# A change to a kernel

A Trainium2 kernel in raw Bass. Each change is traced through the code before it is run; then its result is given, and at the end why.

## The inputs

From the reference program:

~~~python
kernel_name = 'mk_vit_tower_cls_d2_tok_img1024_r4_f31f1c'
~~~

The reference program's inputs, by name, type and shape:

~~~text
x: float32 [16, 3, 96, 96]
cls_tok: float32 [1, 1, 256]
L0_tok_ln1_g: float32 [768]
L0_tok_ln1_b: float32 [768]
L0_tok_W_proj: float32 [768, 256]
L0_tok_b_proj: float32 [256]
L0_tok_ln2_g: float32 [256]
L0_tok_ln2_b: float32 [256]
L0_tok_cls_token: float32 [1, 1, 256]
L0_tok_pos_emb: float32 [1, 37, 256]
L0_attn_ln_gamma: float32 [256]
L0_attn_ln_beta: float32 [256]
L0_attn_W_qkv: float32 [256, 768]
L0_attn_b_qkv: float32 [768]
L0_attn_W_proj: float32 [256, 256]
L0_attn_b_proj: float32 [256]
L0_ffn_gate_w: float32 [8, 256]
L0_ffn_lb_bias: float32 [8]
L0_ffn_w1: float32 [8, 256, 256]
L0_ffn_w2: float32 [8, 256, 256]
L0_ffn_cfc: float32 [256, 256]
L0_ffn_cproj: float32 [256, 256]
L1_attn_Wq: float32 [256, 256]
L1_attn_bq: float32 [256]
L1_attn_Wk: float32 [256, 256]
L1_attn_bk: float32 [256]
L1_attn_Wv: float32 [256, 256]
L1_attn_bv: float32 [256]
L1_attn_Wo: float32 [256, 256]
L1_attn_bo: float32 [256]
L1_ffn_wg: float32 [256, 8]
L1_ffn_W1: float32 [8, 256, 1024]
L1_ffn_b1: float32 [8, 1024]
L1_ffn_W2: float32 [8, 1024, 256]
L1_ffn_b2: float32 [8, 256]
~~~

## The kernel

This version passes the check below. Parts that the changes do not touch are left out, as marked.

~~~python
import concourse.bass as bass
from concourse import mybir
from contextlib import ExitStack
from math import ceil
ALU = mybir.AluOpType
ACT = mybir.ActivationFunctionType
AX_X = mybir.AxisListType.X
F32 = mybir.dt.float32
F32R = mybir.dt.float32r
BF16 = mybir.dt.bfloat16
U32 = mybir.dt.uint32
P = 128
B = 16
T = 38
N = B * T
NT = 5
NP = NT * P
HALF = N // 2
D = 256
KC = D // P
PD = 768
PC = PD // P
H = 16
DH = D // H
HM = P // DH
NPAIR = B // 2
SLOT = 64
E = 8
CAP = int(N / E * 1.25) + 1
FF = 1024
FC = FF // P
SCALE = float(DH) ** -0.5
EPS = 1e-5
TOK_GROUPS = ((0, 2), (2, 4), (4, 5))
RING = 3
COLS = {}
_at = 0
for _name, _n in (("ln1_g", PC), ("ln1_b", PC), ("lng", KC), ("lnb", KC),
# ... lines 39 to 42 left out
NCOLS = _at
ROWS = {}
# ... lines 45 to 48 left out
NROWS = _at
def vit_kernel(nc, patches, scale_tok, shift_a, shift_b, w_patch, w_qkv, w_out, gate, w_moe, w_attn1, wg, w1, w2,
               cols, rows, b2_rows, iota_slots, ident, band, spread, upper, out):
    with ExitStack() as ctx:
        def sb(name, shape, dt=F32):
            return ctx.enter_context(nc.sbuf_tensor(name, shape, dt))
        def sem(name):
            return ctx.enter_context(nc.semaphore(name))
        def part(whole, at, shape, dt=F32):
            n = 1
            for x in shape:
                n *= x
            words = n // 2 if dt == BF16 else n
            ap = whole[:, at:at + words]
            if dt == BF16:
                ap = ap.bitcast(BF16)
            names = "abcd"[:len(shape)]
            spec = f"p ({' '.join(names)}) -> p {' '.join(names)}"
            return ap.rearrange(spec, **dict(zip(names, shape))), at + words
        ps = ctx.enter_context(nc.psum_tensor("ps", [P, 8, 512], F32))
        col = sb("col", [P, NCOLS])
        row = sb("row", [P, NROWS])
        idn = sb("idn", [P, P])
        bandm = sb("bandm", [T, HM * T], BF16)
        spreadm = sb("spreadm", [T, P], BF16)
        upperm = sb("upperm", [P, 2, P], BF16)
        onesm = sb("onesm", [P, P])
        neghalf = sb("neghalf", [P, NT])
        wo0 = sb("wo0", [P, KC, D])
        gatew = sb("gatew", [P, KC, E])
        wgw = sb("wgw", [P, KC, E])
        wat1 = sb("wat1", [P, KC, 4 * D])
        weights = sb("weights", [P, RING * (KC * FF + FC * D)])
        wmoe, _ = part(weights, 0, [E + 1, 2 * KC, D])
        fw1, at = part(weights, 0, [RING, KC, FF])
        fw2, at = part(weights, at, [RING, FC, D])
        early = sb("early", [P, PC * D + KC * 3 * D])
        wz, at = part(early, 0, [PC, D])
        wqkv0, _ = part(early, at, [KC, 3 * D])
        b2r, at = part(early, 0, [E, D])
        iota, _ = part(early, at, [E * CAP])
        values = sb("values", [P, B * HM * 2 * DH])
        vbd, _ = part(values, 0, [B, HM, 2 * DH])
# ... lines 92 to 94 left out
        zt = sb("zt", [P, NT, D])
        h = sb("h", [P, NT, D])
        hb = sb("hb", [P, NT, D])
        xn = sb("xn", [P, NT, D])
        xT = sb("xT", [P, KC, NP])
# ... lines 100 to 102 left out
        st = sb("st", [P, NT, 2, 6])
        mv = sb("mv", [P, NT, 2])
        ve = sb("ve", [P, NT])
        rstd = sb("rstd", [P, NT])
        sd = sb("sd", [P, 2, H, T])
        pe_ = sb("pe_", [P, 4, H, SLOT])
# ... lines 109 to 111 left out
        pT = sb("pT", [P, 2, HM, 2, T])
# ... lines 113 to 128 left out
        with ExitStack() as stage:
            tok, ztr, gsc, sha, shb = (stage.enter_context(nc.sbuf_tensor(n, [P, *x], F32)) for n, x in (
                ("tok", (NT, PD)), ("ztr", (PC, NP)), ("gsc", (NT, D)), ("sha", (NT, D)), ("shb", (NT, D))))
        with ExitStack() as stage:
            kbd = stage.enter_context(nc.sbuf_tensor("kbd", [P, KC, HM, N], F32))
        with ExitStack() as stage:
            xh, xl, w1h, w1l, w2h, w2l, hh, hl = (
                stage.enter_context(nc.sbuf_tensor(n, [P, *x], F32R)) for n, x in (
                    ("xh", (KC, NP)), ("xl", (KC, NP)), ("w1h", (2, KC, D)), ("w1l", (2, KC, D)),
                    ("w2h", (2, KC, D)), ("w2l", (2, KC, D)), ("hh", (2, KC, N)), ("hl", (2, KC, N))))
        with ExitStack() as stage:
            selT = stage.enter_context(nc.sbuf_tensor("selT", [CAP, E, NP], F32R))
            with ExitStack() as inner:
                th, tl, sel = (inner.enter_context(nc.sbuf_tensor(n, [P, *x], F32R)) for n, x in (
                    ("th", (NT, D)), ("tl", (NT, D)), ("sel", (NT, E * CAP))))
            with ExitStack() as inner:
                yh, yl = (inner.enter_context(nc.sbuf_tensor(n, [CAP, E, D], F32R)) for n in ("yh", "yl"))
        def c_(name, i=0, n=1):
            return col[:, COLS[name][0] + i:COLS[name][0] + i + n]
        def r_(name):
            return row[:, ROWS[name][0]:ROWS[name][1]]
        ld_tok = [sem(f"ld_tok{t}") for t in range(NT)]
        ld = {n: sem("ld_" + n) for n in ("col", "row", "b2", "iota", "idn", "masks", "wz", "tokc", "wqkv0", "wo0",
                                          "gate", "wat1")}
        ld_moe = [sem(f"ld_moe{e}") for e in range(E + 1)]
        ld_f = [sem(f"ld_f{r}") for r in range(RING)]
        consts = sem("consts")
        dve = sem("dve")
        var_ready = sem("var_ready")
        rstd_ready = sem("rstd_ready")
        pn_ready = sem("pn_ready")
        ztr_ps = sem("ztr_ps")
        ztr_ready = sem("ztr_ready")
        z_ps = sem("z_ps")
# ... lines 163 to 165 left out
        xn_ready = sem("xn_ready")
        xT_ps = sem("xT_ps")
        xT_ready = sem("xT_ready")
        xl_ready = sem("xl_ready")
        qk_ps = sem("qk_ps")
        kT_ready = sem("kT_ready")
        qT_ready = sem("qT_ready")
# ... lines 173 to 181 left out
        pT_ps = sem("pT_ps")
        pT_ready = sem("pT_ready")
        o_ps = sem("o_ps")
        oT_ready = sem("oT_ready")
        proj_ps = sem("proj_ps")
        lg_ps = sem("lg_ps")
# ... lines 188 to 199 left out
        th_ready = sem("th_ready")
        tl_ready = sem("tl_ready")
# ... lines 202 to 210 left out
        fh_ps = sem("fh_ps")
# ... lines 212 to 217 left out
        res_ready = sem("res_ready")
        stored = sem("stored")
        Y_BANKS = ((0, 1), (2, 3), (4,))
        half_slots = E * CAP // 2
        def expert(n):
            return (n - 1) % (E + 1)
        block = ctx.enter_context(nc.Block())
        @block.sync
        def _(sp):
            def load(dst, src, s):
                sp.dma_start(dst, src).then_inc(s, 16)
            for t in range(2):
                load(tok[:, t, :], patches[:, t, :], ld_tok[t])
            load(idn[:], ident, ld["idn"])
            load(col[:], cols, ld["col"])
            for t in range(2, NT):
                load(tok[:, t, :], patches[:, t, :], ld_tok[t])
            load(wz[:], w_patch, ld["wz"])
            load(row[:], rows, ld["row"])
            load(sha[:], shift_a, ld["tokc"])
            load(shb[:], shift_b, ld["tokc"])
            load(gsc[:], scale_tok, ld["tokc"])
            load(wqkv0[:], w_qkv, ld["wqkv0"])
            load(bandm[:], band, ld["masks"])
            load(spreadm[:], spread, ld["masks"])
            load(upperm[:], upper, ld["masks"])
            load(wo0[:], w_out, ld["wo0"])
            load(gatew[:], gate, ld["gate"])
            load(wgw[:], wg, ld["gate"])
            for n in range(E + 1):
                load(wmoe[:, expert(n)], w_moe[:, expert(n)], ld_moe[expert(n)])
            load(wat1[:], w_attn1, ld["wat1"])
            sp.wait_ge(w1l_ready, E + 1)
            sp.wait_ge(w2l_ready, E + 1)
            load(iota[:], iota_slots, ld["iota"])
            load(b2r[:], b2_rows, ld["b2"])
            for e in range(E):
                if e >= RING:
                    sp.wait_ge(fy_ps, e - RING + 1)
                load(fw1[:, e % RING], w1[:, e], ld_f[e % RING])
                load(fw2[:, e % RING], w2[:, e], ld_f[e % RING])
            for t in range(NT):
                n = min(P, N - t * P)
                sp.wait_ge(res_ready, t + 1)
                sp.dma_start(out[t * P:t * P + n, :], res[0:n, t, :]).then_inc(stored, 16)
            sp.wait_ge(stored, 16 * NT)
        @block.gpsimd
        def _(gp):
            gp.memset(neghalf[:], -0.5).then_inc(consts, 1)
            gp.wait_ge(consts, 1)
            n_rstd = [0]
            def rstd_step(t):
                n_rstd[0] += 1
                gp.wait_ge(var_ready, n_rstd[0])
                gp.tensor_tensor(rstd[:, t:t + 1], ve[:, t:t + 1], neghalf[:, t:t + 1], ALU.pow)\
                  .then_inc(rstd_ready, 1)
            for t in range(NT):
                rstd_step(t)
            gp.memset(qT[:, :, N:NP], 0.0).then_inc(consts, 1)
            gp.memset(oT[:, :, N:NP], 0.0).then_inc(consts, 1)
            gp.wait_ge(ld["tokc"], 48)
            for t in range(NT):
                gp.tensor_tensor(shb[:, t, :], sha[:, t, :], shb[:, t, :], ALU.add).then_inc(shift_ready, 1)
            for step in range(NT + 2):
                for lag in (2, 1, 0):
                    if 0 <= step - lag < NT:
                        rstd_step(step - lag)
            gp.memset(vbd[:], 0.0).then_inc(consts, 1)
            gp.memset(pe_[:], 0.0).then_inc(consts, 1)
            gp.memset(onesm[:], 1.0).then_inc(consts, 1)
            def add_bias(name, n):
                gp.wait_ge(h_ready, NT * n)
                for t in range(NT):
                    gp.tensor_tensor(hb[:, t, :], h[:, t, :], r_(name), ALU.add).then_inc(hb_ready, 1)
            def attention(layer):
                for m in range(KC):
                    gp.wait_ge(kT_ready, 4 * layer + 3 + m)
                    for hh_ in range(HM // 2, HM):
                        ins = gp.tensor_scalar(kbd[:, m, hh_, :], kT[:, m, :], c_("head", hh_), 1.0,
                                               ALU.mult, ALU.mult)
                    ins.then_inc(kbd_pool, 1)
                for p in range(NPAIR):
                    gp.wait_ge(rs_ready, layer * NPAIR + p + 1)
                    w = pe_[:, p % 4, :, 0:T]
                    gp.tensor_tensor(w, w, ri[:, p % 2, :].unsqueeze(2).broadcast_to([P, H, T]), ALU.mult)\
                      .then_inc(pn, 1)
            def low_part(n, k, dst, high_, high_ready, ready):
                gp.wait_ge(high_ready, n + 1)
                gp.tensor_tensor(dst[:, n % 2], wmoe[:, expert(n), k * KC:(k + 1) * KC, :],
                                 high_[:, n % 2].bitcast(F32), ALU.subtract).then_inc(ready, 1)
# ... lines 308 to 322 left out
            attention(1)
            for t in range(NT):
                rstd_step(t)
        @block.scalar
        def _(sc):
            sc.wait_ge(ld["col"], 16)
            for g, (a, b) in enumerate(TOK_GROUPS):
                for i in range(PC // 2):
                    j = g * (PC // 2) + i
# ... lines 332 to 337 left out
            def bank_of_group(g):
                a, b = TOK_GROUPS[g]
                return ps[:, g, 0:KC * (b - a) * P].rearrange("p (c n) -> p c n", c=KC)
            n_xT = [0]
            def xT_evict(kind):
                for g, (a, b) in enumerate(TOK_GROUPS):
                    n_xT[0] += 1
                    sc.wait_ge(xT_ps, n_xT[0])
                    src = bank_of_group(g)
                    if kind == "affine":
                        for c in range(KC):
                            ins = sc.activation(xT[:, c, a * P:b * P], src[:, c, :], ACT.Identity,
                                                scale=c_("lng", c), bias=c_("lnb", c))
                    else:
                        ins = sc.activation((xT if kind == "whole" else xh)[:, :, a * P:b * P], src, ACT.Copy)
                    ins.then_inc(xT_ready, 1)
            def attention(layer):
                xT_evict("whole" if layer else "affine")
                for i, (dst, name, ready) in enumerate(((kT, "bk", kT_ready), (qT, "bq", qT_ready))):
                    for half in range(2):
                        for m in range(KC):
                            n = 4 * i + 2 * half + m
                            sc.wait_ge(qk_ps, 8 * layer + n + 1)
                            sc.activation(dst[:, m, half * HALF:(half + 1) * HALF], ps[:, n, 0:HALF],
                                          ACT.Identity, bias=c_(f"{name}{layer}", m)).then_inc(ready, 1)
                for i in range(NPAIR + 4):
                    n = layer * NPAIR + i
                    if i < NPAIR:
                        sc.wait_ge(s_shifted, n + 1)
                        if i >= 4:
                            sc.wait_ge(pT_ps, n - 4 + 1)
                        elif layer == 0:
                            sc.wait_ge(consts, 6)
                        sc.activation(pe_[:, i % 4, :, 0:T], sd[:, i % 2], ACT.Exp, scale=SCALE)\
                          .then_inc(exp_ready, 1)
                    if i == 1:
                        for g in range(4):
                            sc.wait_ge(v_ps, 4 * layer + g + 1)
                            for par in range(2):
                                q = slice(par * SLOT, (par + 1) * SLOT)
                                src = ps[q, g, :].rearrange("p (b h d) -> p b h d", b=4, h=HM)
                                sc.copy(vbd[q, 4 * g:4 * g + 4, :, par * DH:(par + 1) * DH], src)\
                                  .then_inc(vbd_ready, 1)
                    if 3 <= i < NPAIR + 3:
                        sc.wait_ge(pT_ps, n - 3 + 1)
                        if i - 3 >= 2:
                            sc.wait_ge(o_ps, n - 3 - 1)
                        src = ps[:, 0:2, :].rearrange("p k (h b s) -> p (k h) b s", h=4, b=2)
                        sc.copy(pT[:, (i - 3) % 2], src[:, :, :, 0:T]).then_inc(pT_ready, 1)
                    if i >= 4:
                        p = i - 4
                        sc.wait_ge(o_ps, n - 4 + 1)
                        for m in range(KC):
                            ins = sc.activation(oT[:, m, p * 2 * T:(p + 1) * 2 * T],
                                                ps[:, 2 + p % 2, m * 2 * T:(m + 1) * 2 * T], ACT.Identity,
                                                bias=c_(f"bv{layer}", m))
                        ins.then_inc(oT_ready, 1)
            def high_part(n, k, dst, used, ready):
                if n == 0 or k == 0 and n == 1:
                    pass
                else:
                    sc.wait_ge(*used)
                sc.wait_ge(ld_moe[expert(n)], 16)
                sc.activation(dst[:, n % 2], wmoe[:, expert(n), k * KC:(k + 1) * KC, :], ACT.Copy).then_inc(ready, 1)
            attention(0)
            high_part(0, 0, w1h, None, w1h_ready)
            high_part(1, 0, w1h, None, w1h_ready)
            high_part(0, 1, w2h, None, w2h_ready)
            xT_evict("high")
            for n in range(E + 1):
                for m in range(KC):
                    sc.wait_ge(hid_ps, 2 * n + m + 1)
# ... lines 410 to 425 left out
            xT_evict("whole")
            sc.wait_ge(xn_ready, 4 * NT)
            sc.activation(th[:], xn[:], ACT.Copy).then_inc(th_ready, 1)
            sc.wait_ge(lg_ready, 2)
            sc.activation(sg[:], ga[:], ACT.Exp).then_inc(ex_ready, 1)
            for j in range(4):
                sc.wait_ge(xg_ps, j + 1)
                s = j // 2
                sc.copy(xg[:, j % 2, s * half_slots:(s + 1) * half_slots], ps[:, j, 0:half_slots])\
# ... lines 435 to 438 left out
            def high_y(e):
                sc.wait_ge(yt_ready, e + 1)
                sc.activation(yh[:, e, :], yt[0:CAP, e % 2, :], ACT.Copy).then_inc(yh_ready, 1)
# ... lines 442 to 454 left out
        def _(v):
            own = [0]
            def mark(ins):
                own[0] += 1
                ins.then_inc(dve, 1)
            def settle():
                v.wait_ge(dve, own[0])
            def done(ins):
                mark(ins)
                settle()
            n_rstd = [0]
            def next_rstd():
                n_rstd[0] += 1
                v.wait_ge(rstd_ready, n_rstd[0])
            def stats(src, t):
                settle()
                done(v.bn_stats(st[:, t, 0, :], src[:, t, :]))
                done(v.bn_aggr(mv[:, t, :], st[:, t, 0, :]))
                v.tensor_scalar(ve[:, t:t + 1], mv[:, t, 1:2], EPS, None, ALU.add).then_inc(var_ready, 1)
            def centre(dst, src, t):
                next_rstd()
                return v.tensor_scalar(dst[:, t, :], src[:, t, :], mv[:, t, 0:1], rstd[:, t:t + 1],
                                       ALU.subtract, ALU.mult)
            def patch_stats(t):
                v.wait_ge(ld_tok[t], 16)
                for k in range(2):
                    mark(v.bn_stats(st[:, t, k, :], tok[:, t, k * (PD // 2):(k + 1) * (PD // 2)]))
                settle()
                done(v.bn_aggr(mv[:, t, :], st[:, t].rearrange("p k s -> p (k s)")))
                v.tensor_scalar(ve[:, t:t + 1], mv[:, t, 1:2], EPS, None, ALU.add).then_inc(var_ready, 1)
            patch_stats(0)
            for t in range(NT):
                if t + 1 < NT:
                    patch_stats(t + 1)
                centre(tok, tok, t).then_inc(pn_ready, 1)
            v.wait_ge(ld["row"], 16)
            v.wait_ge(pn_ready, NT)
            for step in range(NT + 3):
                t = step - 3
                if 0 <= t < NT:
                    centre(xn, xn, t).then_inc(xn_ready, 1)
                t = step - 2
                if 0 <= t < NT:
                    mark(centre(xn, h, t))
                    stats(xn, t)
                t = step - 1
                if 0 <= t < NT:
                    if t == 0:
                        v.wait_ge(ld["tokc"], 48)
                    done(v.scalar_tensor_tensor(out=zt[:, t, :], in0=zt[:, t, :], scalar=mv[:, t, 0:1],
                                                in1=gsc[:, t, :], op0=ALU.subtract, op1=ALU.mult))
                    next_rstd()
                    v.wait_ge(shift_ready, t + 1)
                    v.scalar_tensor_tensor(out=h[:, t, :], in0=zt[:, t, :], scalar=rstd[:, t:t + 1],
                                           in1=shb[:, t, :], op0=ALU.mult, op1=ALU.add).then_inc(h_ready, 1)
                    v.wait_ge(h_ready, t + 1)
                    stats(h, t)
                t = step
                if t < NT:
                    v.wait_ge(z_ps, t + 1)
                    mark(v.tensor_tensor(zt[:, t, :], ps[:, (4, 5, 6, 7, 3)[t], 0:D], r_("bz"), ALU.add))
                    stats(zt, t)
            def attention(layer):
                for m in range(KC):
                    v.wait_ge(kT_ready, 4 * layer + 3 + m)
                    for hh_ in range(HM // 2):
                        ins = v.tensor_scalar(kbd[:, m, hh_, :], kT[:, m, :], c_("head", hh_), None, ALU.mult)
                    ins.then_inc(kbd_dve, 1)
                for i in range(NPAIR + 1):
                    if i < NPAIR:
                        n = layer * NPAIR + i
                        v.wait_ge(s_ps, n + 1)
                        s = ps[:, 4 + 2 * (i % 2):6 + 2 * (i % 2), 0:HM * T].rearrange("p m (h k) -> p m h k", h=HM)
                        done(v.tensor_reduce(mx[:, i % 2, :].rearrange("p (m h) -> p m h", m=KC), s, AX_X, ALU.max))
                        if i >= 2:
                            v.wait_ge(exp_ready, n - 1)
                        mb = mx[:, i % 2, :].rearrange("p (m h) -> p m h", m=KC).unsqueeze(3)
                        v.tensor_tensor(sd[:, i % 2].rearrange("p (m h) k -> p m h k", m=KC), s,
                                        mb.broadcast_to([P, KC, HM, T]), ALU.subtract).then_inc(s_shifted, 1)
                    if i >= 1:
                        p = i - 1
                        v.wait_ge(exp_ready, layer * NPAIR + p + 1)
                        done(v.tensor_reduce(rs[:, p % 2, :], pe_[:, p % 4, :, 0:T], AX_X, ALU.add))
                        if p >= 2:
                            v.wait_ge(pn, layer * NPAIR + p - 1)
                        v.reciprocal(ri[:, p % 2, :], rs[:, p % 2, :]).then_inc(rs_ready, 1)
                for step in range(NT + 1):
                    t = step
                    if t < NT:
                        v.wait_ge(proj_ps, layer * NT + t + 1)
                        v.wait_ge(hb_ready, layer * NT + t + 1)
                        mark(v.tensor_tensor(h[:, t, :], ps[:, (4, 5, 6, 7, 3)[t], 0:D], hb[:, t, :], ALU.add))
                        stats(h, t)
                    if step:
                        centre(xn, h, step - 1).then_inc(xn_ready, 1)
            attention(0)
            for g, (a, b) in enumerate(TOK_GROUPS):
                v.wait_ge(xT_ready, len(TOK_GROUPS) + g + 1)
                src = ps[:, g, 0:KC * (b - a) * P].rearrange("p (c n) -> p c n", c=KC)
                v.tensor_tensor(xl[:, :, a * P:b * P], src, xh[:, :, a * P:b * P].bitcast(F32), ALU.subtract)\
                 .then_inc(xl_ready, 1)
            bc = [P, NT, E]
            it = r_("iota").unsqueeze(1).broadcast_to(bc)
            def choices(x):
                for t in range(NT):
                    mark(v.max(m8[:, t, :], x[:, t, :]))
                settle()
                for t in range(NT):
                    mark(v.max_index(i8[:, t, :], m8[:, t, :], x[:, t, :]))
# ... lines 564 to 580 left out
            def squares(n):
                for m in range(KC):
                    v.wait_ge(relu_ready, 2 * n + m + 1)
                    done(v.tensor_tensor(hsq[:, m], rl[:, m], rl[:, m], ALU.mult))
                    v.wait_ge(hh_ready, 2 * n + m + 1)
                    if n >= 2 and m == 0:
                        v.wait_ge(y_ps, 3 * (n - 1))
                    v.tensor_tensor(hl[:, n % 2, m, :].rearrange("p (a b) -> p a b", a=2), hsq[:, m],
                                    hh[:, n % 2, m, :].rearrange("p (a b) -> p a b", a=2).bitcast(F32),
                                    ALU.subtract).then_inc(hl_ready, 1)
            def add_expert(n):
                for k, tiles in enumerate(Y_BANKS):
# ... lines 593 to 595 left out
                    for t in tiles:
# ... lines 597 to 603 left out
                        if n == E:
                            ins.then_inc(h_ready, 1)
                            v.wait_ge(h_ready, NT + t + 1)
                            stats(h, t)
                            if t:
                                centre(xn, h, t - 1).then_inc(xn_ready, 1)
                        elif t == tiles[-1]:
                            ins.then_inc(y_used, 1)
# ... lines 612 to 626 left out
            v.tensor_tensor(ohb[:], it, i8f[:, :, 0:1].broadcast_to(bc), ALU.is_equal).then_inc(oh_ready, 1)
            v.tensor_tensor(ga[:], lg[:], m8[:, :, 0:1].broadcast_to(bc), ALU.subtract).then_inc(lg_ready, 1)
            done(v.tensor_scalar(s5[:, 3, :], i8f[:, :, 0], float(CAP), -1.0, ALU.mult, ALU.add))
            v.wait_ge(th_ready, 1)
            v.tensor_tensor(tl[:], xn[:], th[:].bitcast(F32), ALU.subtract).then_inc(tl_ready, 1)
            v.wait_ge(cum_ps, 1)
            v.wait_ge(oh_ready, 1)
            done(v.tensor_tensor(gb[:], ps[:, 5, 0:NT * E].rearrange("p (t e) -> p t e", e=E), ohb[:], ALU.mult))
# ... lines 635 to 664 left out
        def _(pe):
            def product(out_ap, terms):
                for i, (w, x) in enumerate(terms):
                    ins = pe.matmul(out_ap, w, x, start=(i == 0), stop=(i == len(terms) - 1), skip_group_check=True)
                return ins
            def split_terms(w_parts, x_parts):
                (wh, wl), (xh_, xl_) = w_parts, x_parts
                return [(wh, xh_), (wh, xl_), (wl, xh_)]
            pe.wait_ge(ld["idn"], 16)
            for g, (a, b) in enumerate(TOK_GROUPS):
                pe.wait_ge(pn_ready, b)
                w = (b - a) * P
                for i in range(PC // 2):
                    j = g * (PC // 2) + i
                    if j >= 3:
                        pe.wait_ge(ztr_ready, j - 2)
                    for c in (2 * i, 2 * i + 1):
                        for t in range(a, b):
                            ins = pe.transpose(ps[:, j % 3, (c % 2) * w + (t - a) * P:(c % 2) * w + (t - a + 1) * P],
                                               tok[:, t, c * P:(c + 1) * P], idn[:])
                    ins.then_inc(ztr_ps, 1)
                if g == 0:
                    pe.wait_ge(ld["wz"], 16)
                pe.wait_ge(ztr_ready, 3 * (g + 1))
                for t in range(a, b):
                    product(ps[:, (4, 5, 6, 7, 3)[t], 0:D],
                            [(ztr[:, c, t * P:(t + 1) * P], wz[:, c, :]) for c in range(PC)]).then_inc(z_ps, 1)
            n_xn = [0]
            def xT_make():
                for g, (a, b) in enumerate(TOK_GROUPS):
                    pe.wait_ge(xn_ready, n_xn[0] * NT + b)
                    w = (b - a) * P
                    for c in range(KC):
                        for t in range(a, b):
                            ins = pe.transpose(ps[:, g, c * w + (t - a) * P:c * w + (t - a + 1) * P],
                                               xn[:, t, c * P:(c + 1) * P], idn[:])
                    ins.then_inc(xT_ps, 1)
                n_xn[0] += 1
            def xT_whole():
                pe.wait_ge(xT_ready, len(TOK_GROUPS) * n_xn[0])
            def attention(layer, w, wo, w_in, wo_in):
                xT_make()
# ... lines 707 to 771 left out
                for t in range(NT):
                    pairs = min(NPAIR, ceil((t + 1) * P / (2 * T)))
                    if t == NT - 1:
                        pairs = NPAIR
                    pe.wait_ge(oT_ready, layer * NPAIR + pairs)
                    product(ps[:, (4, 5, 6, 7, 3)[t], 0:D],
                            [(oT[:, k, t * P:(t + 1) * P], wo[:, k, :]) for k in range(KC)]).then_inc(proj_ps, 1)
            attention(0, wqkv0, wo0, ld["wqkv0"], ld["wo0"])
            xT_make()
            pe.wait_ge(ld["gate"], 32)
            def hidden(n):
                pe.wait_ge(w1h_ready, n + 1)
                pe.wait_ge(w1l_ready, n + 1)
                for m in range(KC):
                    if n:
                        pe.wait_ge(relu_ready, 2 * n - 1 + m)
                    else:
                        pe.wait_ge(xl_ready, len(TOK_GROUPS))
                    for half in range(2):
                        cs = slice(half * HALF, (half + 1) * HALF)
                        ins = product(ps[:, 2 * m + half, 0:HALF],
                                      [x for k in range(KC) for x in split_terms(
                                          (w1h[:, n % 2, k, m * P:(m + 1) * P], w1l[:, n % 2, k, m * P:(m + 1) * P]),
                                          (xh[:, k, cs], xl[:, k, cs]))])
                    ins.then_inc(hid_ps, 1)
            def outputs(n):
                pe.wait_ge(w2h_ready, n + 1)
                pe.wait_ge(w2l_ready, n + 1)
                pe.wait_ge(hl_ready, 2 * n + 2)
                for k, tiles in enumerate(Y_BANKS):
                    if n:
                        pe.wait_ge(y_used, 3 * (n - 1) + k + 1)
                    for t in tiles:
                        m = min(P, N - t * P)
                        ts = slice(t * P, t * P + m)
                        ins = product(ps[0:m, 5 + k, (t % 2) * D:(t % 2 + 1) * D],
                                      [x for c in range(KC) for x in split_terms(
                                          (hh[:, n % 2, c, ts], hl[:, n % 2, c, ts]),
                                          (w2h[:, n % 2, c, :], w2l[:, n % 2, c, :]))])
                    ins.then_inc(y_ps, 1)
            hidden(0)
            for t in range(NT):
                ins = product(ps[:, 4, t * E:(t + 1) * E],
                              [(x[:, k, t * P:(t + 1) * P].bitcast(F32), gatew[:, k, :])
                               for k in range(KC) for x in (xh, xl)])
            ins.then_inc(lg_ps, 1)
            for n in range(E + 1):
                if n < E:
                    hidden(n + 1)
                outputs(n)
            attention(1, wat1, wat1[:, :, 3 * D:4 * D], ld["wat1"], ld["wat1"])
            xT_make()
            xT_whole()
            for t in range(NT):
                ins = product(ps[:, 4, t * E:(t + 1) * E],
                              [(xT[:, k, t * P:(t + 1) * P], wgw[:, k, :]) for k in range(KC)])
            ins.then_inc(lg_ps, 1)
            pe.wait_ge(oh_ready, 1)
            for t in range(NT):
                ins = product(ps[:, 5, t * E:(t + 1) * E],
# ... lines 832 to 849 left out
                if t >= 3:
                    ins.then_inc(slotb_ps, 1)
            def up(e):
                pe.wait_ge(ld_f[e % RING], 32 * (e // RING + 1))
                pe.wait_ge(xg_ready, 2 if e == 0 else 4)
                if e >= 2:
                    pe.wait_ge(gelu_ready, 2 * (e - 1))
                for q in range(2):
                    for f in range(4 * q, 4 * q + 4):
                        ins = product(ps[:, 2 * (e % 2) + q, (f % 4) * CAP:(f % 4 + 1) * CAP],
                                      [(fw1[:, e % RING, k, f * P:(f + 1) * P], xg[:, k, e * CAP:(e + 1) * CAP])
                                       for k in range(KC)])
                    ins.then_inc(fh_ps, 1)
            def down(e):
                pe.wait_ge(gelu_ready, 2 * e + 2)
                if e >= 2:
                    pe.wait_ge(yt_ready, e - 1)
                product(ps[0:CAP, 4 + e % 2, 0:D],
                        [(hT[:, e % 2, f, :], fw2[:, e % RING, f, :]) for f in range(FC)]).then_inc(fy_ps, 1)
# ... lines 869 to 879 left out
def layouts(x, cls_tok, L0_tok_ln1_g, L0_tok_ln1_b, L0_tok_W_proj, L0_tok_b_proj, L0_tok_ln2_g, L0_tok_ln2_b,
# ... lines 881 to 887 left out
    def by_token(a):
        a = np.concatenate([a.reshape(N, -1), np.zeros((NP - N, a.shape[-1]), f32)])
        return np.ascontiguousarray(a.reshape(NT, P, -1).transpose(1, 0, 2))
    def by_row(w):
        return np.ascontiguousarray(w.reshape(-1, P, w.shape[-1]).transpose(1, 0, 2))
    def by_col(a):
        return a.reshape(-1, P).T
    def odd_even(w):
        return w.reshape(w.shape[0], H // 2, 2, DH).transpose(0, 2, 1, 3).reshape(w.shape[0], D)
# ... lines 897 to 899 left out
    scale_tok = wide.copy()
    scale_tok[:, 2:] = L0_tok_ln2_g
    shift_a = wide.copy()
    shift_a[:, 0] = cls_tok[0, 0]
    shift_a[:, 1:] = L0_tok_pos_emb[0]
    shift_b = wide.copy()
# ... lines 906 to 911 left out
    w1 = np.ascontiguousarray(L1_ffn_W1.reshape(E, KC, P, FF).transpose(2, 0, 1, 3))
    w2 = np.ascontiguousarray(L1_ffn_W2.reshape(E, FC, P, D).transpose(2, 0, 1, 3))
# ... lines 914 to 922 left out
    band = np.tile(np.where(near, 0.0, -1e30).astype(f32), (1, HM))
# ... lines 924 to 938 left out
def kernel(**inputs):
# ... lines 940 to 945 left out
    args = [nc.dram_tensor(name, a.shape, mb.dt.from_np(a.dtype), kind="ExternalInput").ap()
            for name, a in arrays.items()]
    result = nc.dram_tensor("out_0", (N, D), mb.dt.float32, kind="ExternalOutput").ap()
# ... lines 949 to 952 left out
~~~

## The check

Each version is built for the chip and then run in the instruction-level simulator with its race detector on. The run must end, and the outputs must be finite and agree with the reference within bounds. A version can fail by a data race, a semaphore race, a deadlock, NaN or inf, wrong values, a read of memory that it has not written, or a refusal by the build. The simulator fills memory that was never written with NaN and refuses most reads of bytes that still belong to an earlier tile.

## Change 1, to the kernel above

~~~diff
--- before.py
+++ after.py
@@ -32,6 +32,7 @@
 SCALE = float(DH) ** -0.5
 EPS = 1e-5
 TOK_GROUPS = ((0, 2), (2, 4), (4, 5))
+WARM = (30, 0, 0, 0)
 RING = 3
 COLS = {}
 _at = 0
@@ -74,6 +75,7 @@
         upperm = sb("upperm", [P, 2, P], BF16)
         onesm = sb("onesm", [P, P])
         neghalf = sb("neghalf", [P, NT])
+        first_use = sb("first_use", [P, 2])
         wo0 = sb("wo0", [P, KC, D])
         gatew = sb("gatew", [P, KC, E])
         wgw = sb("wgw", [P, KC, E])
@@ -148,10 +150,11 @@
         def r_(name):
             return row[:, ROWS[name][0]:ROWS[name][1]]
         ld_tok = [sem(f"ld_tok{t}") for t in range(NT)]
-        ld = {n: sem("ld_" + n) for n in ("col", "row", "b2", "iota", "idn", "masks", "wz", "tokc", "wqkv0", "wo0",
+        ld = {n: sem("ld_" + n) for n in ("col", "row", "b2", "iota", "idn", "masks", "wz", "gsc", "shift", "wqkv0", "wo0",
                                           "gate", "wat1")}
         ld_moe = [sem(f"ld_moe{e}") for e in range(E + 1)]
-        ld_f = [sem(f"ld_f{r}") for r in range(RING)]
+        ld_f1 = [sem(f"ld_f1_{r}") for r in range(RING)]
+        ld_f2 = [sem(f"ld_f2_{r}") for r in range(RING)]
         consts = sem("consts")
         dve = sem("dve")
         var_ready = sem("var_ready")
@@ -218,6 +221,7 @@
         res_ready = sem("res_ready")
         stored = sem("stored")
         Y_BANKS = ((0, 1), (2, 3), (4,))
+        Z_BANKS = (4, 5, 6, 7, 3)
         half_slots = E * CAP // 2
         def expert(n):
             return (n - 1) % (E + 1)
@@ -234,9 +238,9 @@
                 load(tok[:, t, :], patches[:, t, :], ld_tok[t])
             load(wz[:], w_patch, ld["wz"])
             load(row[:], rows, ld["row"])
-            load(sha[:], shift_a, ld["tokc"])
-            load(shb[:], shift_b, ld["tokc"])
-            load(gsc[:], scale_tok, ld["tokc"])
+            load(gsc[:], scale_tok, ld["gsc"])
+            load(sha[:], shift_a, ld["shift"])
+            load(shb[:], shift_b, ld["shift"])
             load(wqkv0[:], w_qkv, ld["wqkv0"])
             load(bandm[:], band, ld["masks"])
             load(spreadm[:], spread, ld["masks"])
@@ -253,9 +257,11 @@
             load(b2r[:], b2_rows, ld["b2"])
             for e in range(E):
                 if e >= RING:
+                    sp.wait_ge(fh_ps, 2 * (e - RING + 1))
+                load(fw1[:, e % RING], w1[:, e], ld_f1[e % RING])
+                if e >= RING:
                     sp.wait_ge(fy_ps, e - RING + 1)
-                load(fw1[:, e % RING], w1[:, e], ld_f[e % RING])
-                load(fw2[:, e % RING], w2[:, e], ld_f[e % RING])
+                load(fw2[:, e % RING], w2[:, e], ld_f2[e % RING])
             for t in range(NT):
                 n = min(P, N - t * P)
                 sp.wait_ge(res_ready, t + 1)
@@ -264,6 +270,8 @@
         @block.gpsimd
         def _(gp):
             gp.memset(neghalf[:], -0.5).then_inc(consts, 1)
+            gp.memset(onesm[:], 1.0).then_inc(consts, 1)
+            gp.memset(vbd[:], 0.0).then_inc(consts, 1)
             gp.wait_ge(consts, 1)
             n_rstd = [0]
             def rstd_step(t):
@@ -275,16 +283,14 @@
                 rstd_step(t)
             gp.memset(qT[:, :, N:NP], 0.0).then_inc(consts, 1)
             gp.memset(oT[:, :, N:NP], 0.0).then_inc(consts, 1)
-            gp.wait_ge(ld["tokc"], 48)
+            gp.memset(pe_[:], 0.0).then_inc(consts, 1)
+            gp.wait_ge(ld["shift"], 32)
             for t in range(NT):
                 gp.tensor_tensor(shb[:, t, :], sha[:, t, :], shb[:, t, :], ALU.add).then_inc(shift_ready, 1)
-            for step in range(NT + 2):
-                for lag in (2, 1, 0):
+            for step in range(NT + 1):
+                for lag in (1, 0):
                     if 0 <= step - lag < NT:
                         rstd_step(step - lag)
-            gp.memset(vbd[:], 0.0).then_inc(consts, 1)
-            gp.memset(pe_[:], 0.0).then_inc(consts, 1)
-            gp.memset(onesm[:], 1.0).then_inc(consts, 1)
             def add_bias(name, n):
                 gp.wait_ge(h_ready, NT * n)
                 for t in range(NT):
@@ -323,8 +329,12 @@
             attention(1)
             for t in range(NT):
                 rstd_step(t)
+            gp.wait_ge(th_ready, 1)
+            gp.tensor_tensor(tl[:], xn[:], th[:].bitcast(F32), ALU.subtract).then_inc(tl_ready, 1)
         @block.scalar
         def _(sc):
+            sc.wait_ge(consts, 1)
+            sc.activation(first_use[:, 0:1], neghalf[:, 0:1], ACT.Exp)
             sc.wait_ge(ld["col"], 16)
             for g, (a, b) in enumerate(TOK_GROUPS):
                 for i in range(PC // 2):
@@ -349,7 +359,9 @@
                             ins = sc.activation(xT[:, c, a * P:b * P], src[:, c, :], ACT.Identity,
                                                 scale=c_("lng", c), bias=c_("lnb", c))
                     else:
-                        ins = sc.activation((xT if kind == "whole" else xh)[:, :, a * P:b * P], src, ACT.Copy)
+                        if kind == "split":
+                            sc.activation(xh[:, :, a * P:b * P], src, ACT.Copy)
+                        ins = sc.activation(xT[:, :, a * P:b * P], src, ACT.Copy)
                     ins.then_inc(xT_ready, 1)
             def attention(layer):
                 xT_evict("whole" if layer else "affine")
@@ -362,6 +374,12 @@
                                           ACT.Identity, bias=c_(f"{name}{layer}", m)).then_inc(ready, 1)
                 for i in range(NPAIR + 4):
                     n = layer * NPAIR + i
+                    if 3 <= i < NPAIR + 3:
+                        sc.wait_ge(pT_ps, n - 3 + 1)
+                        if i - 3 >= 2:
+                            sc.wait_ge(o_ps, n - 3 - 1)
+                        src = ps[:, 0:2, :].rearrange("p k (h b s) -> p (k h) b s", h=4, b=2)
+                        sc.copy(pT[:, (i - 3) % 2], src[:, :, :, 0:T]).then_inc(pT_ready, 1)
                     if i < NPAIR:
                         sc.wait_ge(s_shifted, n + 1)
                         if i >= 4:
@@ -378,12 +396,6 @@
                                 src = ps[q, g, :].rearrange("p (b h d) -> p b h d", b=4, h=HM)
                                 sc.copy(vbd[q, 4 * g:4 * g + 4, :, par * DH:(par + 1) * DH], src)\
                                   .then_inc(vbd_ready, 1)
-                    if 3 <= i < NPAIR + 3:
-                        sc.wait_ge(pT_ps, n - 3 + 1)
-                        if i - 3 >= 2:
-                            sc.wait_ge(o_ps, n - 3 - 1)
-                        src = ps[:, 0:2, :].rearrange("p k (h b s) -> p (k h) b s", h=4, b=2)
-                        sc.copy(pT[:, (i - 3) % 2], src[:, :, :, 0:T]).then_inc(pT_ready, 1)
                     if i >= 4:
                         p = i - 4
                         sc.wait_ge(o_ps, n - 4 + 1)
@@ -403,7 +415,7 @@
             high_part(0, 0, w1h, None, w1h_ready)
             high_part(1, 0, w1h, None, w1h_ready)
             high_part(0, 1, w2h, None, w2h_ready)
-            xT_evict("high")
+            xT_evict("split")
             for n in range(E + 1):
                 for m in range(KC):
                     sc.wait_ge(hid_ps, 2 * n + m + 1)
@@ -428,6 +440,7 @@
             sc.activation(th[:], xn[:], ACT.Copy).then_inc(th_ready, 1)
             sc.wait_ge(lg_ready, 2)
             sc.activation(sg[:], ga[:], ACT.Exp).then_inc(ex_ready, 1)
+            sc.activation(first_use[:, 1:2], neghalf[:, 0:1], ACT.Gelu)
             for j in range(4):
                 sc.wait_ge(xg_ps, j + 1)
                 s = j // 2
@@ -466,11 +479,12 @@
             def next_rstd():
                 n_rstd[0] += 1
                 v.wait_ge(rstd_ready, n_rstd[0])
-            def stats(src, t):
+            def stats(src, t, twice=False):
                 settle()
-                done(v.bn_stats(st[:, t, 0, :], src[:, t, :]))
+                done(v.bn_stats(st[:, t, 0, :], src))
                 done(v.bn_aggr(mv[:, t, :], st[:, t, 0, :]))
-                v.tensor_scalar(ve[:, t:t + 1], mv[:, t, 1:2], EPS, None, ALU.add).then_inc(var_ready, 1)
+                a, b = (1.0 + EPS, EPS * EPS) if twice else (1.0, EPS)
+                v.tensor_scalar(ve[:, t:t + 1], mv[:, t, 1:2], a, b, ALU.mult, ALU.add).then_inc(var_ready, 1)
             def centre(dst, src, t):
                 next_rstd()
                 return v.tensor_scalar(dst[:, t, :], src[:, t, :], mv[:, t, 0:1], rstd[:, t:t + 1],
@@ -487,33 +501,25 @@
                 if t + 1 < NT:
                     patch_stats(t + 1)
                 centre(tok, tok, t).then_inc(pn_ready, 1)
-            v.wait_ge(ld["row"], 16)
-            v.wait_ge(pn_ready, NT)
-            for step in range(NT + 3):
-                t = step - 3
-                if 0 <= t < NT:
-                    centre(xn, xn, t).then_inc(xn_ready, 1)
+            v.wait_ge(ld["gsc"], 16)
+            for step in range(NT + 2):
                 t = step - 2
                 if 0 <= t < NT:
-                    mark(centre(xn, h, t))
-                    stats(xn, t)
+                    centre(xn, h, t).then_inc(xn_ready, 1)
                 t = step - 1
                 if 0 <= t < NT:
-                    if t == 0:
-                        v.wait_ge(ld["tokc"], 48)
-                    done(v.scalar_tensor_tensor(out=zt[:, t, :], in0=zt[:, t, :], scalar=mv[:, t, 0:1],
+                    done(v.scalar_tensor_tensor(out=zt[:, t, :], in0=ps[:, Z_BANKS[t], 0:D], scalar=mv[:, t, 0:1],
                                                 in1=gsc[:, t, :], op0=ALU.subtract, op1=ALU.mult))
                     next_rstd()
                     v.wait_ge(shift_ready, t + 1)
                     v.scalar_tensor_tensor(out=h[:, t, :], in0=zt[:, t, :], scalar=rstd[:, t:t + 1],
                                            in1=shb[:, t, :], op0=ALU.mult, op1=ALU.add).then_inc(h_ready, 1)
                     v.wait_ge(h_ready, t + 1)
-                    stats(h, t)
+                    stats(h[:, t, :], t, twice=True)
                 t = step
                 if t < NT:
                     v.wait_ge(z_ps, t + 1)
-                    mark(v.tensor_tensor(zt[:, t, :], ps[:, (4, 5, 6, 7, 3)[t], 0:D], r_("bz"), ALU.add))
-                    stats(zt, t)
+                    stats(ps[:, Z_BANKS[t], 0:D], t)
             def attention(layer):
                 for m in range(KC):
                     v.wait_ge(kT_ready, 4 * layer + 3 + m)
@@ -543,15 +549,15 @@
                     if t < NT:
                         v.wait_ge(proj_ps, layer * NT + t + 1)
                         v.wait_ge(hb_ready, layer * NT + t + 1)
-                        mark(v.tensor_tensor(h[:, t, :], ps[:, (4, 5, 6, 7, 3)[t], 0:D], hb[:, t, :], ALU.add))
-                        stats(h, t)
+                        mark(v.tensor_tensor(h[:, t, :], ps[:, Z_BANKS[t], 0:D], hb[:, t, :], ALU.add))
+                        stats(h[:, t, :], t)
                     if step:
                         centre(xn, h, step - 1).then_inc(xn_ready, 1)
             attention(0)
             for g, (a, b) in enumerate(TOK_GROUPS):
                 v.wait_ge(xT_ready, len(TOK_GROUPS) + g + 1)
-                src = ps[:, g, 0:KC * (b - a) * P].rearrange("p (c n) -> p c n", c=KC)
-                v.tensor_tensor(xl[:, :, a * P:b * P], src, xh[:, :, a * P:b * P].bitcast(F32), ALU.subtract)\
+                v.tensor_tensor(xl[:, :, a * P:b * P], xT[:, :, a * P:b * P], xh[:, :, a * P:b * P].bitcast(F32),
+                                ALU.subtract)\
                  .then_inc(xl_ready, 1)
             bc = [P, NT, E]
             it = r_("iota").unsqueeze(1).broadcast_to(bc)
@@ -604,7 +610,7 @@
                         if n == E:
                             ins.then_inc(h_ready, 1)
                             v.wait_ge(h_ready, NT + t + 1)
-                            stats(h, t)
+                            stats(h[:, t, :], t)
                             if t:
                                 centre(xn, h, t - 1).then_inc(xn_ready, 1)
                         elif t == tiles[-1]:
@@ -627,8 +633,6 @@
             v.tensor_tensor(ohb[:], it, i8f[:, :, 0:1].broadcast_to(bc), ALU.is_equal).then_inc(oh_ready, 1)
             v.tensor_tensor(ga[:], lg[:], m8[:, :, 0:1].broadcast_to(bc), ALU.subtract).then_inc(lg_ready, 1)
             done(v.tensor_scalar(s5[:, 3, :], i8f[:, :, 0], float(CAP), -1.0, ALU.mult, ALU.add))
-            v.wait_ge(th_ready, 1)
-            v.tensor_tensor(tl[:], xn[:], th[:].bitcast(F32), ALU.subtract).then_inc(tl_ready, 1)
             v.wait_ge(cum_ps, 1)
             v.wait_ge(oh_ready, 1)
             done(v.tensor_tensor(gb[:], ps[:, 5, 0:NT * E].rearrange("p (t e) -> p t e", e=E), ohb[:], ALU.mult))
@@ -670,27 +674,51 @@
             def split_terms(w_parts, x_parts):
                 (wh, wl), (xh_, xl_) = w_parts, x_parts
                 return [(wh, xh_), (wh, xl_), (wl, xh_)]
+            def keep_warm(n, bank, col_):
+                for _ in range(n):
+                    pe.matmul(ps[:, bank, col_:col_ + P], onesm[:], onesm[:], start=True, stop=True,
+                              skip_group_check=True)
+            pe.wait_ge(consts, 2)
+            keep_warm(WARM[0], 0, 0)
             pe.wait_ge(ld["idn"], 16)
-            for g, (a, b) in enumerate(TOK_GROUPS):
-                pe.wait_ge(pn_ready, b)
-                w = (b - a) * P
-                for i in range(PC // 2):
-                    j = g * (PC // 2) + i
-                    if j >= 3:
-                        pe.wait_ge(ztr_ready, j - 2)
+            steps = [(g, i) for g in range(len(TOK_GROUPS)) for i in range(PC // 2)]
+            for j in range(len(steps) + 3):
+                if j >= 3:
+                    g, i = steps[j - 3]
+                    a, b = TOK_GROUPS[g]
+                    if i == 0:
+                        pe.wait_ge(ld["row"], 16)
+                        for t in range(a, b):
+                            pe.matmul(ps[:, Z_BANKS[t], 0:D], onesm[0:1, :], r_("bz")[0:1, :], start=True, stop=False,
+                                      skip_group_check=True)
+                    pe.wait_ge(ld["wz"], 16)
+                    pe.wait_ge(ztr_ready, j - 2)
+                    for t in range(a, b):
+                        for c in (2 * i, 2 * i + 1):
+                            ins = pe.matmul(ps[:, Z_BANKS[t], 0:D], ztr[:, c, t * P:(t + 1) * P], wz[:, c, :],
+                                            start=False, stop=(c == PC - 1), skip_group_check=True)
+                        if i == PC // 2 - 1:
+                            ins.then_inc(z_ps, 1)
+                if j < len(steps):
+                    g, i = steps[j]
+                    a, b = TOK_GROUPS[g]
+                    pe.wait_ge(pn_ready, b)
+                    w = (b - a) * P
                     for c in (2 * i, 2 * i + 1):
                         for t in range(a, b):
                             ins = pe.transpose(ps[:, j % 3, (c % 2) * w + (t - a) * P:(c % 2) * w + (t - a + 1) * P],
                                                tok[:, t, c * P:(c + 1) * P], idn[:])
                     ins.then_inc(ztr_ps, 1)
-                if g == 0:
-                    pe.wait_ge(ld["wz"], 16)
-                pe.wait_ge(ztr_ready, 3 * (g + 1))
-                for t in range(a, b):
-                    product(ps[:, (4, 5, 6, 7, 3)[t], 0:D],
-                            [(ztr[:, c, t * P:(t + 1) * P], wz[:, c, :]) for c in range(PC)]).then_inc(z_ps, 1)
             n_xn = [0]
-            def xT_make():
+            def logits(g, w):
+                pe.wait_ge(ld["gate"], 32)
+                pe.wait_ge(xT_ready, len(TOK_GROUPS) * n_xn[0] + g + 1)
+                for t in range(*TOK_GROUPS[g]):
+                    ins = product(ps[:, 4, t * E:(t + 1) * E],
+                                  [(xT[:, k, t * P:(t + 1) * P], w[:, k, :]) for k in range(KC)])
+                if t == NT - 1:
+                    ins.then_inc(lg_ps, 1)
+            def xT_make(gate_w=None):
                 for g, (a, b) in enumerate(TOK_GROUPS):
                     pe.wait_ge(xn_ready, n_xn[0] * NT + b)
                     w = (b - a) * P
@@ -699,6 +727,10 @@
                             ins = pe.transpose(ps[:, g, c * w + (t - a) * P:c * w + (t - a + 1) * P],
                                                xn[:, t, c * P:(c + 1) * P], idn[:])
                     ins.then_inc(xT_ps, 1)
+                    if gate_w is not None and g:
+                        logits(g - 1, gate_w)
+                if gate_w is not None:
+                    logits(len(TOK_GROUPS) - 1, gate_w)
                 n_xn[0] += 1
             def xT_whole():
                 pe.wait_ge(xT_ready, len(TOK_GROUPS) * n_xn[0])
@@ -774,11 +806,10 @@
                     if t == NT - 1:
                         pairs = NPAIR
                     pe.wait_ge(oT_ready, layer * NPAIR + pairs)
-                    product(ps[:, (4, 5, 6, 7, 3)[t], 0:D],
+                    product(ps[:, Z_BANKS[t], 0:D],
                             [(oT[:, k, t * P:(t + 1) * P], wo[:, k, :]) for k in range(KC)]).then_inc(proj_ps, 1)
             attention(0, wqkv0, wo0, ld["wqkv0"], ld["wo0"])
-            xT_make()
-            pe.wait_ge(ld["gate"], 32)
+            xT_make(gatew)
             def hidden(n):
                 pe.wait_ge(w1h_ready, n + 1)
                 pe.wait_ge(w1l_ready, n + 1)
@@ -810,22 +841,12 @@
                                           (w2h[:, n % 2, c, :], w2l[:, n % 2, c, :]))])
                     ins.then_inc(y_ps, 1)
             hidden(0)
-            for t in range(NT):
-                ins = product(ps[:, 4, t * E:(t + 1) * E],
-                              [(x[:, k, t * P:(t + 1) * P].bitcast(F32), gatew[:, k, :])
-                               for k in range(KC) for x in (xh, xl)])
-            ins.then_inc(lg_ps, 1)
             for n in range(E + 1):
                 if n < E:
                     hidden(n + 1)
                 outputs(n)
             attention(1, wat1, wat1[:, :, 3 * D:4 * D], ld["wat1"], ld["wat1"])
-            xT_make()
-            xT_whole()
-            for t in range(NT):
-                ins = product(ps[:, 4, t * E:(t + 1) * E],
-                              [(xT[:, k, t * P:(t + 1) * P], wgw[:, k, :]) for k in range(KC)])
-            ins.then_inc(lg_ps, 1)
+            xT_make(wgw)
             pe.wait_ge(oh_ready, 1)
             for t in range(NT):
                 ins = product(ps[:, 5, t * E:(t + 1) * E],
@@ -850,7 +871,7 @@
                 if t >= 3:
                     ins.then_inc(slotb_ps, 1)
             def up(e):
-                pe.wait_ge(ld_f[e % RING], 32 * (e // RING + 1))
+                pe.wait_ge(ld_f1[e % RING], 16 * (e // RING + 1))
                 pe.wait_ge(xg_ready, 2 if e == 0 else 4)
                 if e >= 2:
                     pe.wait_ge(gelu_ready, 2 * (e - 1))
@@ -861,6 +882,7 @@
                                        for k in range(KC)])
                     ins.then_inc(fh_ps, 1)
             def down(e):
+                pe.wait_ge(ld_f2[e % RING], 16 * (e // RING + 1))
                 pe.wait_ge(gelu_ready, 2 * e + 2)
                 if e >= 2:
                     pe.wait_ge(yt_ready, e - 1)
~~~

### Trace

1. The diff in order.
- `WARM`, `first_use` [P,2]: a constant, and 8 bytes per partition.
- `ld["tokc"]` becomes `ld["gsc"]` and `ld["shift"]`; `ld_f` becomes `ld_f1`, `ld_f2`; `Z_BANKS` names (4,5,6,7,3).
- SP: gsc is loaded first; the fw1 load waits on `fh_ps`, fw2 on `fy_ps`.
- GpSimd: the onesm, vbd and pe_ memsets move up; the rstd loop has two lags; `tl` arrives from DVE.
- ACT: two dummy activations; evict kind "split" writes xh and xT; the pT copy moves before Exp.
- DVE: `stats` takes an AP and `twice`; the embedding reads z from PSUM; xl reads xT; `tl` and its wait go.
- PE: warm matmuls, z accumulated step by step with a bias matmul, gate logits inside `xT_make`, split FFN waits.

2. `consts`. The order was neghalf, qT, oT, vbd, pe_, onesm; it is now neghalf 1, onesm 2, vbd 3, qT 4, oT 5, pe_ 6. GpSimd's `wait_ge(consts, 1)` now follows three increments: could another meet it? All come from one queue, which the Trainium skill's PSUM page calls strict FIFO, and the cores take each instruction in turn, so the first completion is neghalf's. Core k also reads only the neghalf partitions it wrote. ACT's first wait (1) covers neghalf, PE's 2 covers onesm, and ACT's 6 still covers everything.

3. A hidden wait on an old `consts` value in the partly omitted attention code? All six memsets precede the shift adds on GpSimd. `shift_ready` gates h, h gates xn, and PE waits on `xn_ready`. So attention on PE starts after them whatever value is used. Early vbd: `values` has other views in omitted lines; no printed embedding instruction names one.

4. Token loads. DVE waits gsc 16 (one DMA); GpSimd waits shift 32 (two DMAs, the full total). DVE reads shb only after `shift_ready`. These are full counts with no partial wait.

5. PE embedding loop: 9 steps, j = 0..11. At j=3, step 0: bias into banks 4 and 5 with `start=True`, then wait `ztr_ready` 1, c=0,1 with `start=False`. At j=5, step 2: `ztr_ready` 3, c=4,5, `z_ps` per tile. At j=11, step 8: `ztr_ready` 9, tile 4 in bank 3. Step k needs eviction k+1 = j-2, which matches. The same wait frees bank j%3 for the transposes of step j. Does a transpose clear bits of an open group? Transposes use banks 0-2, groups 3-7, and the zero region is one bank. The bias writes all 128 partitions and columns 0:256, so every accumulated element is set. K=1 operands both start at partition 0, and row is waited for with 16. Warm matmuls write bank 0, later overwritten by PE alone.

6. Removed `wait_ge(ld["row"], 16)` on DVE. PE waits for row, then `z_ps` reaches DVE, and `h_ready` reaches GpSimd's `r_(name)`. Both readers stay covered.
Removed `wait_ge(pn_ready, NT)`: it ordered mv reuse after `centre(tok, ...)`. `z_ps` 1 comes at j=5, after PE's waits reached `pn_ready` 4; `z_ps` 5 comes after 5. The reuse stays ordered.

7. rstd order. DVE's var order is z0, h0, z1, h1, ..., h4. GpSimd: step 0 gives tile 0; step 1 lag 1 gives 0 then 1; step 5 gives 4. DVE consumes z0 at step 1, h0 then z1 at step 2, h4 at step 6. Ten on both sides. In a step mv[:,t] is used by the z product before `stats(h[:, t, :], ...)` overwrites it, and `h_ready` is awaited between.

8. The `twice` algebra: y=(h-m)/sqrt(v+e), var y = v/(v+e), so the second division gives (h-m)/sqrt(v+e(v+e)) = 1/sqrt(v(1+e)+e²). The code has a=1+EPS, b=EPS², in op order mult, add. Exact up to rounding. `xn_ready` still rises NT per phase, so `4 * NT` holds.

9. DVE reading PSUM: bn_stats has one PSUM input; `scalar_tensor_tensor` has one PSUM tensor and gsc in SBUF. Both legal. Each z bank is complete at `z_ps` t+1, while PE works on other banks. PE's qk writes to these banks come after all five xn, hence after these reads.

10. pT copy before Exp at iteration i: it waits `pT_ps` for pair i-3. Does that need exp(i)? Pair i-3 needs rs(i-3), which DVE does after `s_shifted` of i-2, needing only older exps; GpSimd's multiply follows. Scores i+1 need `s_shifted` i-1, and i+3 needs exp(i-1); only i+4 needs exp(i). The o products ahead need pT(i-4) and oT(i-6), already done at i-1 and i-2. At i=3 the v copies of i=1 are past; at i=8..10 there is no Exp. The PE body is left out; no printed dependency closes a cycle.

11. "split" evict: per group ACT writes xh, then xT, incrementing on xT; ACT is FIFO, so `xT_ready` covers both. DVE computes xT-xh after counts 4, 5, 6, and PE's hidden waits `xl_ready` 3. Old xT readers were PE's qkv, ordered by `xT_ps`. The later "whole" overwrite follows PE work that waited on `xl_ready`.

12. `logits`: `n_xn` increments after the calls. For gatew n_xn=1: waits 4, 5, 6; for wgw n_xn=3: waits 10, 11, 12. Both match `n_xT`. logits(0) writes bank 4: was proj tile 0 read? Group 1 first waited `xn_ready` up to tile 3, after DVE's read of bank 4. `lg_ps` rises once per call, at t=4. The dropped `xT_whole` is subsumed by wait 12. ACT's evictions depend only on transposes issued earlier than each wait, so no cycle appears.

13. `tl` on GpSimd: SBUF operands, F32R output as in `low_part`. It waits `th_ready`, which follows `xn_ready` 20, so xn is final and the kbd readers under tl are finished. GpSimd has already delivered its last rstd steps, so th cannot wait on it. The dropped DVE wait covered only tl's input; later printed DVE work does not read th.

14. FFN: fw1 e=3 waits `fh_ps` 2 (both halves of up(0)); fw2 e=3 waits `fy_ps` 1; e=7 waits 10 and 5. up(3) waits `ld_f1[0]` 32, down(3) `ld_f2[0]` 32, up(7) `ld_f1[1]` 48. Each slot has one DMA in flight per semaphore. SP order puts fw1(4) behind down(0), which needs no later load.

15. Dummy activations read neghalf after `consts` 1 and write separate, unread columns. Gelu's availability rests on the kernel's own gelu phase, which is omitted.

16. Nothing found fails. The riskiest new access is the z accumulation in banks 3-7 among transposes, closed by `start=True` on the bias per bank and `pe.wait_ge(ztr_ready, j - 2)`. Next is the earlier pT wait, whose PE side is omitted. The forecast is a pass.

Verdict before the run: it passes the check (chance of passing: 86 in 100).

### Result

The version passed the check.

## Why change 1 passed

A near version failed with a data race:

~~~text
PsumBankConflict: PSUM bank conflict (core 0): DVE READ(ps) and the earlier Activation READ(ps) both use PSUM bank 0, partitions 0-31, and nothing orders them: the earlier instruction is Activation instruction #78 and engine DVE is only synchronized with Activation instructions through #77.
Prior Instruction I-446 : ACT Activation out=[dt.float32@xT_set:[[1280, 128], [640, 2], [1, 256]]] in=[dt.float32@ps_set:[[4096, 128], [1, 512]], 0, 1, 0] func=ActivationFunctionType.Copy  update:S[xT_ready]++1
[cut]
~~~

From that version to this one:

~~~diff
--- before.py
+++ after.py
@@ -170,5 +170,4 @@
         xT_ps = sem("xT_ps")
         xT_ready = sem("xT_ready")
-        xh_ready = sem("xh_ready")
         xl_ready = sem("xl_ready")
         qk_ps = sem("qk_ps")
@@ -362,5 +361,5 @@
                     else:
                         if kind == "split":
-                            sc.activation(xh[:, :, a * P:b * P], src, ACT.Copy).then_inc(xh_ready, 1)
+                            sc.activation(xh[:, :, a * P:b * P], src, ACT.Copy)
                         ins = sc.activation(xT[:, :, a * P:b * P], src, ACT.Copy)
                     ins.then_inc(xT_ready, 1)
@@ -557,7 +556,7 @@
             attention(0)
             for g, (a, b) in enumerate(TOK_GROUPS):
-                v.wait_ge(xh_ready, g + 1)
-                src = ps[:, g, 0:KC * (b - a) * P].rearrange("p (c n) -> p c n", c=KC)
-                v.tensor_tensor(xl[:, :, a * P:b * P], src, xh[:, :, a * P:b * P].bitcast(F32), ALU.subtract)\
+                v.wait_ge(xT_ready, len(TOK_GROUPS) + g + 1)
+                v.tensor_tensor(xl[:, :, a * P:b * P], xT[:, :, a * P:b * P], xh[:, :, a * P:b * P].bitcast(F32),
+                                ALU.subtract)\
                  .then_inc(xl_ready, 1)
             bc = [P, NT, E]
~~~

The tightest place is the split eviction. For each group ACT now reads PSUM bank g twice: `sc.activation(xh[:, :, a * P:b * P], src, ACT.Copy)`, then the copy into `xT`, which alone carries `ins.then_inc(xT_ready, 1)`.

DVE waits `v.wait_ge(xT_ready, len(TOK_GROUPS) + g + 1)`, that is 4, 5, 6, and computes `xl` from `xT` and `xh`, both in SBUF. It no longer reads bank g.

The near version raised `xh_ready` after the first copy, and DVE then read `src` from the same bank while ACT's second copy still could. The message names that pair: DVE's READ(ps), and the earlier ACT Copy writing `xT_set` with `update:S[xT_ready]++1`, on bank 0, with DVE synchronized only through #77, one instruction short of #78. DVE's wait was met by an earlier update than the second copy's.

The deciding rule, in the message and on the Trainium skill's PSUM page: two engines must not access one bank and quadrant unordered, reads against reads included. That page measured such reads returning wrong data on trn2, so the near version would likely do harm on a chip (not run). Originally one ACT copy read the bank, and DVE waited for its `xT_ready`.

PE's `hidden(0)` reuses the banks only after `pe.wait_ge(xl_ready, len(TOK_GROUPS))`.

The trace in hindsight. The forecast was right. Step 11 decided it: it has `xT_ready` covering both ACT copies, DVE waiting for 4, 5, 6 and computing `xT` minus `xh`. It does not say that bank g has two ACT readers or that a DVE read of it would conflict, and step 16 ranked the z accumulation as riskiest.

No step that bears on the result is false; the equation in step 8 drops the factor (h-m) on its right side, while the `a` and `b` it derives are right.

Step 10 reasons about score and output products whose PE lines are left out; steps 3, 13 and 15 also lean on omitted code. The pass settles for the simulator that the earlier pT copy makes no deadlock and that the Gelu call builds and runs; it settles nothing about the chip.

To carry over. When a change adds a second ACT read of a PSUM bank, check which of the two reads carries the increment that another engine waits on, and whether that engine touches the same bank afterwards; two reads conflict as well.
